# A change to a kernel

A Trainium2 kernel in raw Bass. Each change is traced through the code before it is run; then its result is given, and at the end why.

## The inputs

From the reference program:

~~~python
kernel_name = 'mk_xattn_ffn_d2_seqx_r4_8f49d8'
~~~

The reference program's inputs, by name, type and shape:

~~~text
x: float32 [8, 256, 256]
ctx_768: float32 [8, 256, 192]
mask_BxS_bf1: bool [8, 256]
mask_BxS2_bf1: bool [8, 256]
L0_xattn_Wq: float32 [256, 128]
L0_xattn_Wk: float32 [192, 128]
L0_xattn_Wv: float32 [192, 256]
L0_xattn_W_film_in: float32 [256, 512]
L0_xattn_b_film_in: float32 [512]
L0_xattn_W_film_out: float32 [256, 512]
L0_xattn_b_film_out: float32 [512]
L0_xattn_g_norm_in: float32 [256]
L0_xattn_b_norm_in: float32 [256]
L0_xattn_g_norm_out: float32 [256]
L0_xattn_b_norm_out: float32 [256]
L0_xattn_g_ffn: float32 [256]
L0_xattn_b_ffn: float32 [256]
L0_xattn_W1: float32 [256, 1024]
L0_xattn_b1: float32 [1024]
L0_xattn_W2: float32 [1024, 256]
L0_xattn_b2: float32 [256]
L0_xattn_log_dt: float32 [256]
L0_xattn_A_re: float32 [256, 64]
L0_xattn_A_im: float32 [256, 64]
L0_xattn_C_re: float32 [256, 64]
L0_xattn_C_im: float32 [256, 64]
L0_xattn_D_skip: float32 [256]
L0_xattn_mod_gate: float32 []
L0_ffn_q_nw: float32 [255, 256]
L0_ffn_q_nb: float32 [255]
L0_ffn_q_w1: float32 [256, 256, 16]
L0_ffn_q_b1: float32 [256, 16]
L0_ffn_q_w2: float32 [256, 16, 256]
L0_ffn_q_b2: float32 [256, 256]
L0_ffn_k_nw: float32 [255, 256]
L0_ffn_k_nb: float32 [255]
L0_ffn_k_w1: float32 [256, 256, 16]
L0_ffn_k_b1: float32 [256, 16]
L0_ffn_k_w2: float32 [256, 16, 256]
L0_ffn_k_b2: float32 [256, 256]
L0_ffn_v_nw: float32 [255, 256]
L0_ffn_v_nb: float32 [255]
L0_ffn_v_w1: float32 [256, 256, 16]
L0_ffn_v_b1: float32 [256, 16]
L0_ffn_v_w2: float32 [256, 16, 256]
L0_ffn_v_b2: float32 [256, 256]
L0_ffn_f_nw: float32 [255, 256]
L0_ffn_f_nb: float32 [255]
L0_ffn_f_w1: float32 [256, 256, 16]
L0_ffn_f_b1: float32 [256, 16]
L0_ffn_f_w2: float32 [256, 16, 256]
L0_ffn_f_b2: float32 [256, 256]
L1_xattn_wq: float32 [256, 256]
L1_xattn_bq: float32 [256]
L1_xattn_wk: float32 [192, 256]
L1_xattn_bk: float32 [256]
L1_xattn_wv: float32 [192, 256]
L1_xattn_bv: float32 [256]
L1_xattn_wo: float32 [256, 256]
L1_xattn_bo: float32 [256]
L1_ffn_router_w: float32 [256, 8]
L1_ffn_router_bias: float32 []
L1_ffn_gate_w: float32 [8, 256, 128]
L1_ffn_up_w: float32 [8, 256, 128]
L1_ffn_down_w: float32 [8, 128, 256]
L1_ffn_s_gate_w: float32 [256, 512]
L1_ffn_s_up_w: float32 [256, 512]
L1_ffn_s_down_w: float32 [512, 256]
~~~

## The kernel

This version passes the check below. Parts that the changes do not touch are left out, as marked.

~~~python
from contextlib import ExitStack
import numpy as np
import concourse.bass as bass
from concourse import mybir
ALU = mybir.AluOpType
ACT = mybir.ActivationFunctionType
AX_X = mybir.AxisListType.X
F32 = mybir.dt.float32
BF16 = mybir.dt.bfloat16
I32 = mybir.dt.int32
U8 = mybir.dt.uint8
P = 128
B = 8
S = 256
D = 256
# ... lines 16 to 18 left out
DC = D // P
NT = B * ST
H0, DH0, TOPK = 4, 32, 32
HID = 4 * D
HC = HID // P
# ... lines 24 to 28 left out
NN, NL, LW, DEPTH = 255, 256, 16, 8
# ... lines 30 to 40 left out
GL = 16
NG = NL // GL
GH = GL * LW
# ... lines 44 to 72 left out
    def __init__(self, eng, handle, turn=0, per=0):
# ... lines 74 to 78 left out
    def wait(self, n=None):
# ... lines 80 to 87 left out
class Core:
    def __init__(self, nc, ctx, dram):
        self.nc, self.ctx, self.dram, self.own = nc, ctx, dram, []
# ... lines 91 to 104 left out
    def sb(self, ctx, name, shape, dt=F32, side="left"):
        return ctx.enter_context(self.nc.sbuf_tensor(name, shape, dt, side=side))
# ... lines 107 to 110 left out
        for part, n in zip(parts, sizes):
# ... lines 112 to 121 left out
    def ps(self, ctx, name, shape, dt=F32):
        return ctx.enter_context(self.nc.psum_tensor(name, shape, dt))
# ... lines 124 to 129 left out
    def phase(self, stage, *args, **kwargs):
        self.own = []
        stage(self, *args, **kwargs)
        self.nc.clear_and_free_semaphores(self.own)
# ... lines 134 to 143 left out
class FirstWeights:
    LOADS, LATE = 16, 7
    def __init__(self, core, ctx):
        self.dram = core.dram
        def sb(name, shape, dt=F32):
            return core.sb(ctx, "a_" + name, shape, dt)
# ... lines 150 to 159 left out
        w1, b1 = sb("w1", [P, DC, HID]), sb("b1", [P, HC])
        w2 = sb("w2", [P, HC, D])
# ... lines 162 to 199 left out
def first_stage(core, ctx, kr, ki, weights, leaves, tokens):
    nc, dram = core.nc, core.dram
    R = H0 * ST
    HALF = R // 2
    HD = D // 2
    with ExitStack() as own:
        def sb(name, shape, dt=F32):
            return core.sb(own, name, shape, dt)
# ... lines 208 to 219 left out
        turn = sb("s4_turned_spectrum", [P, 2, D])
# ... lines 221 to 226 left out
        part = [part0, part1]
# ... lines 228 to 284 left out
        y_first, y_sb, y_ps = sig("a_y_first"), sig("a_y"), sig("a_y_ps")
        xt_pre, xt_sb = sig("a_xt_pre"), sig("a_xt")
        h_var, h_rs, h_sb = sig("a_h_var"), sig("a_h_rstd"), sig("a_h")
# ... lines 288 to 302 left out
        with nc.Block() as block:
# ... lines 304 to 331 left out
            def _(pool):
# ... lines 333 to 356 left out
                def film_gains():
# ... lines 358 to 369 left out
                    for n, at, add in ((0, 0, g_in), (0, D, b_in)):
                        here = film[n][unit, 0, at:at + D]
                        pool.tensor_tensor(here, here, add[unit], ALU.add).then_inc(film_set, 1)
                    here = film[1][unit, 0, 0:D]
                    pool.tensor_scalar(here, here, 1.0, None, ALU.add).then_inc(film_set, 1)
# ... lines 375 to 401 left out
                def block_products(m):
                    x, y, part = ([t[:, n].rearrange("p (j d) -> p j d", j=2) for n in range(k)]
                                  for t, k in ((spec, 2), (yspec, 2), (prod, 4)))
                    own = [t[:, 0:1].to_broadcast([P, 2, D]) for t in (kr, ki)]
# ... lines 406 to 413 left out
                    pool.tensor_tensor(y[1], part[2], part[3], ALU.add).then_inc(y_first.s, 1)
# ... lines 415 to 422 left out
                    pool.tensor_tensor(y[1][:, 1], y[1][:, 1], part[2][:, 0], ALU.add
                                       ).then_inc(y_sb.s, 1)
# ... lines 425 to 491 left out
            def _(act):
# ... lines 493 to 564 left out
                def projected(f):
                    reached(act, proj_ps, f)
                    released(act, score_ps, f)
                    own = slice(0, 2 if f < 2 else 1)
                    act.activation(qk[:, own], pB[:, own], ACT.Copy).then_inc(proj_sb.s, 1)
# ... lines 570 to 594 left out
                def step(i):
# ... lines 596 to 604 left out
                    if has(e):
# ... lines 606 to 610 left out
                        last.then_inc(h_sb.s, 1)
# ... lines 612 to 692 left out
                for t, ps in ((kr, pC), (ki, pH)):
                    act.activation(t[:], ps[:], ACT.Copy, scale=2.0).then_inc(spectrum_in, 1)
# ... lines 695 to 960 left out
            def _(pe):
# ... lines 962 to 1084 left out
                def step(i):
# ... lines 1086 to 1163 left out
                    if has(m):
# ... lines 1165 to 1176 left out
                        last.then_inc(y_ps.s, 1)
# ... lines 1178 to 1194 left out
def standard_factors(core, pool, do, out, hold, var, halves=None):
# ... lines 1196 to 1211 left out
    def __init__(self, core, ctx, name, kinds, tiles=ST, lasting=False):
        self.core, self.kinds, self.tiles = core, kinds, tiles
# ... lines 1214 to 1241 left out
UNITS = NT + NG8 - 1
# ... lines 1243 to 1251 left out
class Leaves:
# ... lines 1253 to 1256 left out
        self.unit_leaf = core.sb(ctx, "unit_leaf", [P, NG8])
# ... lines 1258 to 1265 left out
    def build(self, pool, do):
        do(pool.memset(self.path[:], 0.0))
        for level in range(DEPTH):
            nodes = 1 << level
            for c in range(1 if level < DEPTH - 1 else 2):
                for half, sign in enumerate((-1.0, 1.0)):
                    here = self.path[:, c, :].rearrange("p (a h i) -> p a h i", a=nodes, h=2)
                    here = here[:, :, half, :]
# ... lines 1274 to 1278 left out
        for h in range(2):
            here = self.table[:, h, 0:NG8]
# ... lines 1281 to 1291 left out
        here = self.bit[:]
# ... lines 1293 to 1295 left out
        do(pool.affine_select(out=here, in_=here, compare_op=ALU.is_ge, fill=0.0, base=WORD - 1,
# ... lines 1297 to 1304 left out
    def convert(self, dve, do):
# ... lines 1306 to 1316 left out
        do.mark(dve.tensor_copy(self.unit_leaf[:], units))
        do.mark(dve.tensor_tensor(self.bit[:], self.bit[:], self.power[:].bitcast(F32), ALU.mult))
    CONVERT_STEPS = 10
class GroupWeights:
    def __init__(self, core, ctx):
        self.w1 = core.sb(ctx, "leaf_w1", [P, DC, NG8 * P])
        self.w2 = core.sb(ctx, "leaf_w2", [P, NG8 * D])
# ... lines 1324 to 1329 left out
    def load_pair(self, sp, f, pair):
        at = (f * PAIRS8 + pair) * P
        rows = self.rows[at:at + P]
        for c in range(DC):
            sp.dma_start(self.w1[:, c, pair * GH:(pair + 1) * GH],
                         rows[:, c * GH:(c + 1) * GH]).then_inc(self.pair_in[pair], 16)
        sp.dma_start(self.w2[:, pair * 2 * D:(pair + 1) * 2 * D],
# ... lines 1337 to 1343 left out
class Places:
    def __init__(self, core, ctx, nf):
        self.groups = core.sb(ctx, f"groups{nf}", [P, nf, NT, NG8], BF16)
        self.earlier = core.sb(ctx, f"earlier_groups{nf}", [P, nf, NT + 1, NG8], BF16)
class Routing:
    NF = 3
    ITEMS = B + 2 * B
    def __init__(self, core, ctx, tokens, leaves, places, rows, nw, xnT, banks, spaces):
        self.core, self.tokens, self.leaves = core, tokens, leaves
        self.places, self.rows, self.nw, self.xnT = places, rows, nw, xnT
        def sb(n, shape, dt=F32):
            return core.sb(ctx, "r_" + n, shape, dt)
# ... lines 1356 to 1358 left out
        psX, psL, psS = banks
        self.psT = psX[0][:].rearrange("p (c s) -> p c s", c=DC)
        self.psG = psX[1][:, 0:ST * (NG8 + 1)].rearrange("p (t g) -> p t g", t=ST)
        self.psL, self.psS = ([b[:].rearrange("p (c s) -> p c s", c=2) for b in part]
                              for part in (psL, psS))
        self.loaded = [core.sem(f"r_loaded{f}") for f in range(self.NF)]
        (self.ready, self.var, self.rs, self.norm, self.T_ps, self.T_sb, self.L_ps, self.side_sb,
         self.S_ps, self.leaf_sb, self.G_ps, self.G_sb, self.routed, self.rows_out) = (
            core.sem("r_" + n) for n in ("ready", "var", "factor_out", "norm", "T_ps", "T_sb", "L_ps",
                                         "side_sb", "S_ps", "leaf_sb", "G_ps", "G_sb", "routed",
# ... lines 1369 to 1395 left out
    def act_find(self, act, n):
        act.wait_ge(self.S_ps, n + 1)
        if n >= 2:
            act.wait_ge(self.G_ps, n - 1)
        act.activation(self.leaf[n % 2][:], self.psS[n % 2], ACT.Relu, bias=self.leaves.margin[:]
                       ).then_inc(self.leaf_sb, 1)
    def act(self, act):
        self.act_turned(act, 0)
        for i in range(self.ITEMS + 1):
# ... lines 1405 to 1408 left out
    def dve_first(self, dve, do):
# ... lines 1410 to 1419 left out
        self.leaves.convert(dve, do)
# ... lines 1421 to 1446 left out
    def dve_take(self, dve, do, n):
        b, f = self.item(n)
        groups, earlier = self.places.groups, self.places.earlier
        dve.wait_ge(self.G_ps, n + 1)
        at = slice(b * ST, (b + 1) * ST)
        do.mark(dve.tensor_copy(groups[:, f, at, :], self.psG[:, :, 0:NG8]))
        dve.tensor_copy(self.rows[:, at, leaf_at(f)], self.psG[:, :, NG8]).then_inc(self.G_sb, 1)
        for t in range(b * ST, (b + 1) * ST):
            do.wait()
            last = dve.tensor_tensor(earlier[:, f, t + 1, :], earlier[:, f, t, :],
                                     groups[:, f, t, :], ALU.add)
# ... lines 1458 to 1483 left out
    def pe_follow(self, pe, n):
# ... lines 1485 to 1487 left out
        for h in range(2):
            for c, k in enumerate((P, self.MASKED)):
                last = pe.matmul(self.psS[n % 2][:, h, :],
                                 self.leaves.path[0:k, c, h * P:(h + 1) * P],
                                 self.side[n % 2][0:k, c, :], start=(c == 0), stop=(c == 1))
        last.then_inc(self.S_ps, 1)
    def pe_look_up(self, pe, n):
# ... lines 1495 to 1497 left out
        for t in range(ST):
            for h in range(2):
                last = pe.matmul(self.psG[:, t, :], self.leaf[n % 2][:, h, t * P:(t + 1) * P],
                                 self.leaves.table[:, h, :], start=(h == 0), stop=(h == 1))
        last.then_inc(self.G_ps, 1)
class LastBiases:
    def __init__(self, core, leaf_i, weights):
        self.core, self.leaf_i, self.weights = core, leaf_i, weights
        self.added = core.lasting_sem("last_biases_added")
    def add(self, pool, b):
        for t in range(b * ST, (b + 1) * ST):
            pool.indirect_dma_start(
                self.core.x[:, t, :], None, self.core.dram["group_b2"],
                bass.IndirectOffsetOnAxis(self.leaf_i[:, t, 3:4], 0),
# ... lines 1512 to 1515 left out
    def sync_ahead(self, sp):
        self.weights.load(sp)
# ... lines 1518 to 1529 left out
class RowsAhead:
    BATCHES = 4
    def __init__(self, core, ctx):
        self.core = core
# ... lines 1534 to 1537 left out
    def pool(self, pool, rest):
        for b in range(self.BATCHES):
            for n in range(2):
                if b:
                    pool.wait_ge(self.landed[b - 1][n], 16 * ST)
                for t in range(ST):
                    pool.indirect_dma_start(
                        self.rows[:, b, n, t, :], None, self.core.sorted_y[n],
                        bass.IndirectOffsetOnAxis(
                            self.core.back[:, n, b * ST + t:b * ST + t + 1], 0)
                        ).then_inc(self.landed[b][n], 16)
                    rest(pool)
def group_products(core, name, first, nf, leaves, weights, places, rows, beside, gelu=False,
# ... lines 1551 to 1556 stand in the diff
            return core.sb(own, f"{name}_{n}", shape, dt)
        run = [sb(f"start{n}", [P, NG8 // 2 + NG8]) for n in range(2)]
        reach, below = sb("reach", [P, NG8]), sb("below", [P, 2, NG8])
        passed, step = sb("passed", [P, 2]), sb("step", [P, nf])
        words = sb("words", [1, WORDS, nf], I32)
        slot = sb("slot", [P, nf, NT])
        token_i, leaf_row = (sb(n, [P, nf, NT], I32) for n in ("token_i", "row_leaf"))
        sorted_leaf = sb("sorted_leaf", [P, nf, NT])
# ... lines 1565 to 1570 left out
            "numbered", "found_ps", "found_in", "column_in"))
        xT, nw = core.shared(own, f"{name}_xT", [[DC + 1, NT * P]], [[3, DC, NN]])
        if nf > 1:
            ys = [sb("y", [P, NT * D]), ahead.space]
            xnT = ahead.space[:].rearrange("p (b c s) -> p b c s", b=B, c=DC)
        else:
# ... lines 1577 to 1585 stand in the diff
        counted, count_in, ranked, steps_at, words_ps, words_in = (
            core.sem(f"{name}_{n}") for n in ("counted", "count_in", "ranked", "steps_at", "words_ps",
                                              "words_in"))
        slots_in, chain = core.sem(name + "_slots_in"), core.sem(name + "_steps")
        tile_in = [core.sem(f"{name}_tile_in{n}") for n in range(RING)]
        seeded = [core.sem(f"{name}_seeded{t}") for t in range(NT)]
        stored = [[core.sem(f"{name}_stored{n}_{t}") for t in range(NT)] for n in range(min(nf, 2))]
        x_ps, x_sb, w_sb, h_ps, h_act, h_sb, y_ps, y_sb, blank = (
            core.sem(f"{name}_{n}") for n in ("x_ps", "x_sb", "w_sb", "h_ps", "h_act", "h_sb",
                                              "y_ps", "y_sb", "blank"))
        route = None
# ... lines 1597 to 1607 stand in the diff
            return min(t + NG8 - 1, UNITS - 1)
        def read_words(eng, f):
            eng.wait_ge(words_in, f + 1)
            return [eng.value_load(words[0:1, w, f:f + 1], min_val=0, max_val=(1 << WORD) - 1)
                    for w in range(WORDS)]
        LATER = 36
        def read_later(eng, found, f, u):
            if f == 0 and u == LATER:
                for k in range(1, nf):
                    found.append(read_words(eng, k))
        def next_group(eng, found, f, u, group):
            if u == 0:
                return 0
            at = u - 1
            bit = eng.alloc_register(f"{name}_bit{f}_{u}")
            here = eng.alloc_register(f"{name}_group{f}_{u}")
            eng.reg_alu(bit, found[f][at // WORD], at % WORD, ALU.logical_shift_right)
            eng.reg_alu(bit, bit, 1, ALU.bitwise_and)
            eng.reg_add(here, group, bit)
            return eng.snap(here, min_val=max(0, u - NT + 1), max_val=min(u, NG8 - 1))
        with nc.Block() as block:
            @block.gpsimd
            def _(pool):
                under_way, rest = [], Rests(core, own, name)
                def gather(f, t):
# ... lines 1633 to 1639 left out
                    under_way.append((tile_in[n % RING], 16 * (n // RING + 1)))
                    pool.indirect_dma_start(
                        xs[n % RING][:], None, core.rows_x if route else core.rows_f,
                        bass.IndirectOffsetOnAxis(token_i[:, f, t:t + 1], 0)
                        ).then_inc(tile_in[n % RING], 16)
                    rest(pool)
                def seed(f, t):
                    if f == 1 and t == 0:
                        pool.wait_ge(route.G_sb, route.ITEMS)
# ... lines 1649 to 1652 left out
                    under_way.append((seeded[t], 16 * (f + 1)))
                    pool.indirect_dma_start(
                        ys[f % 2][:, t * D:(t + 1) * D], None, core.dram["group_b2"],
                        bass.IndirectOffsetOnAxis(leaf_row[:, f, t:t + 1], 0)
# ... lines 1657 to 1660 left out
                if route:
                    route.pool(pool)
                    pool.wait_ge(route.rows_out, 16 * B)
# ... lines 1664 to 1666 left out
                    for f in range(1, nf):
# ... lines 1668 to 1673 left out
                    pool.wait_ge(slots_in, nf)
# ... lines 1675 to 1686 left out
            def _(sp):
                def store(f, t):
                    sp.wait_ge(y_sb, no(f, last_unit(t)) + 1)
                    sp.dma_start(core.sorted_y[first + f][t * P:(t + 1) * P, :],
                                 ys[f % 2][:, t * D:(t + 1) * D]).then_inc(stored[f % 2][t], 16)
                def pair(f, j):
                    sp.wait_ge(y_ps, no(f - 1, min(2 * j + NT + 1, UNITS)))
                    weights.load_pair(sp, first + f, j)
                if route:
                    route.sync(sp)
                    weights.load_biases(sp)
                    for j in range(PAIRS8):
                        weights.load_pair(sp, first, j)
                        if j % 2:
                            route.store(sp, j // 2)
                for f in range(nf):
                    if f + 1 < nf:
# ... lines 1704 to 1711 left out
                if not route:
# ... lines 1713 to 1715 left out
                for t in range(NT):
                    store(nf - 1, t)
                for n, part in enumerate(stored):
                    for t in range(NT):
                        sp.wait_ge(part[t], 16 * len(range(n, nf, 2)))
            @block.scalar
            def _(act):
                def turned(f, t):
                    n = f * NT + t
                    act.wait_ge(x_ps, n + 1)
                    if f:
                        act.wait_ge(y_ps, no(f - 1, last_unit(t)) + 1)
                    act.activation(xT[:, :, t * P:(t + 1) * P],
                                   psX[n % 2][:, 0:(DC + 1) * P].rearrange("p (c k) -> p c k",
                                                                           k=P), ACT.Copy
                                   ).then_inc(x_sb, 1)
                def fetch(f, u, g):
                    if u < NG8 and u % 2 == 0:
                        act.wait_ge(weights.pair_in[u // 2],
                                    weights.PAIR * (pair_base + f + 1))
                    n = no(f, u)
                    if n >= 3:
                        act.wait_ge(h_ps, n - 2)
                    act.activation(w1[n % 3][:], weights.w1[:, :, bass.ds(g * P, P)], ACT.Copy
                                   ).then_inc(w_sb, 1)
# ... lines 1741 to 1749 stand in the diff
                if route:
                    route.act(act)
# ... lines 1752 to 1773 stand in the diff
                LOW = NG8 // 2
                here = at[:].rearrange("p t g -> p (t g)")
                def starts(f, k):
                    if k == 0:
                        dve.wait_ge(counted, f + 1)
# ... lines 1779 to 1786 left out
                def steps(f, k):
                    if k == 0:
# ... lines 1789 to 1792 left out
                        do(dve.scalar_tensor_tensor(reach[:], reach[:], float(NT - 1),
                                                    leaves.group_no[:], ALU.min, ALU.add))
                    else:
                        for j in range(2):
                            do.mark(dve.tensor_scalar(below[:, j], reach[:],
                                                      leaves.row_no[:, j:j + 1], None, ALU.is_le))
# ... lines 1799 to 1802 left out
                def slots(f, k):
                    if k == 0:
                        dve.wait_ge(ranked, f + 1)
                        ranks = psZ if f else psY[0]
# ... lines 1807 to 1809 left out
                        do(dve.tensor_tensor(here, here, places.groups[:, f]
# ... lines 1811 to 1814 left out
                def pack(f):
                    dve.wait_ge(words_ps, f + 1)
                    dve.tensor_copy(words[0:1, :, f], (psZ if f else psX[0])[0:1, 0:WORDS]
                                    ).then_inc(words_in, 1)
                def rank_later(f, u):
                    if f or nf == 1:
# ... lines 1821 to 1849 left out
                def number_tokens():
                    dve.wait_ge(column_in, 1)
                    do.mark(dve.tensor_copy(column[:], column_i[:]))
                    do(dve.tensor_scalar(tile_no[:], leaves.token_no[:], leaves.row_no[:, 0:1],
                                         None, ALU.subtract))
                def locate(f, k):
                    tile, place = tile_row[:, 0], tile_row[:, 1]
                    if k == 0:
# ... lines 1858 to 1870 left out
                        do(dve.tensor_scalar(ids[:, :, 1], is_tile[:], leaves.row_no[:, 0:1], None,
# ... lines 1872 to 1880 left out
                def found_tokens(f):
                    dve.wait_ge(found_ps, f + 1)
                    found = psZ[:, 0:3 * NT].rearrange("p (k t) -> p k t", k=3)
                    do.mark(dve.tensor_copy(sorted_leaf[:, f], found[:, 2]))
                    do(dve.tensor_copy(tile_row[:, 0], found[:, 0]))
                    do.mark(dve.tensor_tensor(token_i[:, f], tile_row[:, 0], found[:, 1], ALU.add))
                    do.mark(dve.tensor_tensor(
                        leaf_row[:, f], sorted_leaf[:, f],
                        leaves.offset[:, first + f:first + f + 1].to_broadcast([P, NT]), ALU.add))
                    do.wait()
                    dve.tensor_copy(tile_row[:, 1, 0:1], tile_row[:, 0, 0:1]).then_inc(found_in, 1)
# ... lines 1892 to 1901 stand in the diff
                        return
                    dve.memset(ys[f % 2][:, t * D:(t + 1) * D], 0.0).then_inc(blank, 1)
                def add(f, u, g):
                    n = no(f, u)
                    dve.wait_ge(y_ps, n + 1)
                    if n:
                        dve.wait_ge(y_sb, n)
                    if nf == 1:
                        dve.wait_ge(blank, f * NT + tile_needed(u) + 1)
                    elif u < NT:
                        dve.wait_ge(seeded[u], 16 * (f + 1))
                    here = ys[f % 2][:, bass.ds(g * -D + u * D, D)]
                    dve.tensor_tensor(here, psY[n % 3][:, 0:D], here, ALU.add).then_inc(y_sb, 1)
                for r in run:
                    do(dve.memset(r[:], 0.0))
                if route:
                    route.dve_first(dve, do)
                    number_tokens()
                    for i in range(route.ITEMS + 2):
                        if i + 2 < B:
                            route.dve_normal(dve, i + 2)
                        if i < route.ITEMS:
                            route.dve_sides(dve, i)
                        if i >= 2:
                            route.dve_take(dve, do, i - 2)
# ... lines 1927 to 1962 left out
                        locate(0, k)
                    found_tokens(0)
                    for k in range(2):
                        steps(0, k)
                    pack(0)
# ... lines 1968 to 1982 stand in the diff
                    rank_later(f, u)
            @block.tensor
            def _(pe):
                def turn(f, t):
                    n = f * NT + t
                    if t == 0:
                        pe.wait_ge(found_in, f + 1)
                    pe.wait_ge(tile_in[n % RING], 16 * (n // RING + 1))
                    if n >= 2:
                        pe.wait_ge(x_sb, n - 1)
                    for c in range(DC):
                        pe.transpose(psX[n % 2][:, c * P:(c + 1) * P],
                                     xs[n % RING][:, c * P:(c + 1) * P], core.ident[:])
                    pe.transpose(psX[n % 2][:, DC * P:(DC + 1) * P],
                                 sorted_leaf[:, f, t:t + 1].to_broadcast([P, P]),
                                 core.ident[:]).then_inc(x_ps, 1)
                def hidden(f, u, g):
# ... lines 2000 to 2009 stand in the diff
                def output(f, u, g):
                    n = no(f, u)
# ... lines 2012 to 2018 stand in the diff
                        pe.wait_ge(route.routed, f + 1)
                    if f:
                        pe.wait_ge(found_in, f)
                    if f > 1:
                        pe.wait_ge(words_in, f)
                    pe.matmul(psZ[:, 0:NG8], core.ones_bf[:], places.earlier[:, f, NT, :],
                              start=True, stop=True).then_inc(counted, 1)
                def rank(f):
                    if f:
                        pe.wait_ge(count_in, f + 1)
                    out = psZ if f else psY[0]
                    pe.matmul(out[:], leaves.tri[:], places.groups[:, f].rearrange("p t g -> p (t g)"),
# ... lines 2031 to 2034 left out
                def words_of(f):
# ... lines 2036 to 2038 left out
                    elif route:
                        pe.wait_ge(route.T_sb, B)
                    out = psZ if f else psX[0]
                    for w in range(WORDS):
                        last = pe.matmul(out[0:1, w:w + 1], leaves.bit[:, w:w + 1], step[:, f:f + 1],
# ... lines 2044 to 2054 left out
                def rank_later(f, u):
                    if f or nf == 1:
# ... lines 2057 to 2069 left out
                if route:
                    route.pe_turn(pe, 0)
                    for i in range(route.ITEMS + 2):
                        if i + 1 < B:
                            route.pe_turn(pe, i + 1)
                        if i < route.ITEMS:
                            route.pe_logits(pe, i)
                        if 1 <= i <= route.ITEMS:
                            route.pe_follow(pe, i - 1)
# ... lines 2079 to 2081 left out
                        if i >= 2:
                            route.pe_look_up(pe, i - 2)
# ... lines 2084 to 2095 left out
                    words_of(0)
                found = [read_words(pe, 0)]
                if route:
                    pe.wait_ge(slots_in, 1)
                    pe.wait_ge(route.G_sb, route.ITEMS)
                    pe.wait_ge(route.leaf_sb, route.ITEMS)
# ... lines 2102 to 2122 stand in the diff
    nc, dram = core.nc, core.dram
    MASKED, SLOTS4 = 127, 4
    with ExitStack() as own:
        def sb(n, shape, dt=F32):
            return core.sb(own, "t_" + n, shape, dt)
# ... lines 2128 to 2136 left out
        psQ = [core.ps(own, f"t_psQ{n}", [P, DC, S]) for n in range(2)]
        psS = core.ps(own, "t_psS", [P, ST, S])
        psO, psY = core.ps(own, "t_psO", [P, ST, D]), core.ps(own, "t_psY", [P, DC, S])
        psL, psF = core.ps(own, "t_psL", [P, 2, S]), core.ps(own, "t_psF", [P, 2, S])
        psG = core.ps(own, "t_psG", [P, ST, NG8 + 1])
# ... lines 2142 to 2145 left out
        (s_ps, max_sb, p_sb, pT_ps, pT_sb, o_ps, y_sb, kept, yT_ps, yT_sb, l_ps, side_sb,
         f_ps, leaf_sb, g_ps, g_sb) = (
            core.sem("t_" + n) for n in ("s_ps", "max_sb", "p_sb", "pT_ps", "pT_sb",
                                         "o_ps", "y_sb", "y_kept", "yT_ps", "yT_sb", "l_ps",
                                         "side_sb", "f_ps", "leaf_sb", "g_ps", "g_sb"))
        mchain, ychain, cchain = (core.sem("t_dve_" + n) for n in ("max", "y", "count"))
        def landed(eng, b, n):
            if n < 2 and b < ahead.BATCHES:
                eng.wait_ge(ahead.landed[b][n], 16 * ST)
            else:
                for here in rows_in[b % SLOTS4][n]:
                    eng.wait_ge(here, 16 * (b // SLOTS4 + (n == 2)))
# ... lines 2158 to 2161 left out
        with nc.Block() as block:
            @block.sync
            def _(sp):
                def store(b):
                    sp.wait_ge(y_sb, b + 1)
# ... lines 2167 to 2174 left out
                for b in range(B):
                    for pair in range(2 * b, 2 * b + 2):
                        weights.load_pair(sp, 3, pair)
# ... lines 2178 to 2182 left out
            def _(pool):
                under_way, rest = [], Rests(core, own, "t")
                def fetch(b, n):
                    for t in range(ST):
                        if len(under_way) >= UNDER_WAY:
                            pool.wait_ge(*under_way[-UNDER_WAY])
                        here = rows_in[b % SLOTS4][n][t]
                        pool.indirect_dma_start(
                            rows_of(b, n)(t), None, core.sorted_y[n],
                            bass.IndirectOffsetOnAxis(
                                core.back[:, n, b * ST + t:b * ST + t + 1], 0)
                            ).then_inc(here, 16)
                        under_way.append((here, 16 * (b // SLOTS4 + (n == 2))))
                        rest(pool)
                for b in range(ahead.BATCHES):
                    fetch(b, 2)
                for b in range(ahead.BATCHES, B):
                    for n in range(2):
                        fetch(b, n)
                    pool.wait_ge(o_ps, b - SLOTS4 + 1)
                    fetch(b, 2)
            @block.scalar
            def _(act):
                def turned(b, n):
                    act.wait_ge(qk_ps[n], b + 1)
                    if b:
                        act.wait_ge(s_ps, b)
                    act.activation(qkT[n][:], psQ[n][:], ACT.Copy).then_inc(qk_sb[n], 1)
# ... lines 2211 to 2217 left out
                def y_turned(b):
# ... lines 2219 to 2221 left out
                    act.activation(yT[:], psY[:], ACT.Copy).then_inc(yT_sb, 1)
                def find(b):
# ... lines 2224 to 2226 left out
                    act.activation(leaf[:], psF[:], ACT.Relu, bias=leaves.margin[:]
                                   ).then_inc(leaf_sb, 1)
                for k in range(B + 3):
# ... lines 2230 to 2232 left out
                    if a < B:
                        turned(a, 0)
                    if 0 <= c < B:
                        y_turned(c)
                    if a < B:
                        turned(a, 1)
                        weigh(a)
            @block.vector
            def _(dve):
# ... lines 2242 to 2250 left out
                def result(b):
# ... lines 2252 to 2254 left out
                    for t in range(ST):
                        here = rows[:, b * ST + t, 0:D]
                        last = dve.scalar_tensor_tensor(here, psO[:, t, :],
                                                        share[b % 2][:, t:t + 1], here,
                                                        ALU.mult, ALU.add)
                    last.then_inc(y_sb, 1)
                    do.end()
                def keep(b):
                    dve.wait_ge(y_sb, b + 1)
# ... lines 2264 to 2279 left out
                def take(b):
# ... lines 2281 to 2283 left out
                    dve.tensor_tensor(leaf_i[:, at, 3], psG[:, :, NG8],
                                      leaves.offset[:, 3:4].to_broadcast([P, ST]), ALU.add)
                    do.mark(dve.tensor_copy(places.groups[:, 0, at, :], psG[:, :, 0:NG8]))
                    dve.tensor_copy(rows[:, at, leaf_at(3)], psG[:, :, NG8]).then_inc(g_sb, 1)
                    for t in range(b * ST, (b + 1) * ST):
                        do.wait()
                        do.mark(dve.tensor_tensor(places.earlier[:, 0, t + 1, :],
                                                  places.earlier[:, 0, t, :],
                                                  places.groups[:, 0, t, :], ALU.add))
# ... lines 2293 to 2314 left out
            def _(pe):
# ... lines 2316 to 2321 left out
                def turn(b, n):
                    landed(pe, b, n)
                    if b:
                        pe.wait_ge(qk_sb[n], b)
                    transposes(psQ[n], rows_of(b, n)).then_inc(qk_ps[n], 1)
# ... lines 2327 to 2339 left out
                def values(b):
                    pe.wait_ge(pT_sb, b + 1)
                    landed(pe, b, 2)
                    if b:
                        pe.wait_ge(y_sb, b)
# ... lines 2345 to 2350 left out
                def turn_y(b):
                    pe.wait_ge(y_sb, b + 1)
                    if b:
                        pe.wait_ge(yT_sb, b)
                    transposes(psY, lambda t: rows[:, b * ST + t, 0:D]).then_inc(yT_ps, 1)
# ... lines 2356 to 2364 left out
                def follow(b):
# ... lines 2366 to 2368 left out
                    for h in range(2):
                        for c, k in enumerate((P, MASKED)):
                            last = pe.matmul(psF[:, h, :], leaves.path[0:k, c, h * P:(h + 1) * P],
# ... lines 2372 to 2414 left out
        def sb(n, shape):
            return core.sb(ctx, "c_" + n, shape, side="right")
# ... lines 2417 to 2444 left out
def second_attention(core, weights, last, ahead, moe_front):
    nc, dram = core.nc, core.dram
    QK_SLOTS = 3
    with ExitStack() as own:
        def sb(n, shape, dt=F32):
            return core.sb(own, "c_" + n, shape, dt)
# ... lines 2451 to 2465 left out
        psY = [core.ps(own, f"c_psY{n}", [P, 2, S]) for n in range(4)]
# ... lines 2467 to 2944 left out
MT = 4
# ... lines 2946 to 2952 left out
        def sb(n, shape, dt=F32):
            return core.sb(ctx, "m_" + n, shape, dt)
# ... lines 2955 to 2982 left out
        self.core = core
# ... lines 2984 to 3010 left out
def moe(core, weights, front):
    nc, dram = core.nc, core.dram
    TURNS = B * S // MS
    with ExitStack() as own:
        def sb(n, shape, dt=F32):
            return core.sb(own, "m_" + n, shape, dt)
# ... lines 3017 to 3029 left out
        psX = core.ps(own, "m_psX", [P, MT, D])
        sig = core.flag
        norm, t_ps, t_sb = front.norm, front.t_ps, front.t_sb
        r_ps, cen, exps, weights, shared, out_sb = (
# ... lines 3034 to 3040 left out
        with nc.Block() as block:
            @block.sync
            def _(sp):
                with sp.Fori(0, TURNS) as i:
                    reached(sp, out_sb, i)
                    sp.dma_start(out[:, bass.ds(i * MT, MT), :], acc[:]).then_inc(stored, 16)
# ... lines 3047 to 3074 left out
            def _(dve):
# ... lines 3076 to 3082 left out
                def router_weights(do, i):
# ... lines 3084 to 3105 left out
                    dve.tensor_tensor(wt[:], wt[:], total[:].unsqueeze(2).to_broadcast(e8),
                                      ALU.mult).then_inc(weights.s, 1)
# ... lines 3108 to 3203 left out
def program(nc, dram):
    with ExitStack() as ctx:
        core = Core(nc, ctx, dram)
        leaf_i = core.sb(ctx, "leaf_rows", [P, NT, 4], I32)
        with ExitStack() as tables:
            leaves = Leaves(core, tables)
            tokens = TokenFactors(core, tables)
            with ExitStack() as first:
                kr = core.sb(first, "kernel_re", [P, 2, D])
                ki = core.sb(first, "kernel_im", [P, 2, D])
                weights = FirstWeights(core, first)
                core.phase(first_stage, first, kr, ki, weights, leaves, tokens)
            with ExitStack() as ffn:
                weights = GroupWeights(core, ffn)
# ... lines 3218 to 3234 left out
def _layout(inputs):
# ... lines 3236 to 3245 left out
    for f in "qkvf":
        w1 = a.pop(f"L0_ffn_{f}_w1").reshape(NG, GL, DC, P, LW).transpose(0, 3, 2, 1, 4)
        b1 = a.pop(f"L0_ffn_{f}_b1").reshape(NG, GH // P, P).transpose(0, 2, 1)
        w2 = a.pop(f"L0_ffn_{f}_w2").reshape(NG, GH // P, P, D).transpose(0, 2, 1, 3)
# ... lines 3250 to 3303 left out
~~~

## The check

Each version is built for the chip and then run in the instruction-level simulator with its race detector on. The run must end, and the outputs must be finite and agree with the reference within bounds. A version can fail by a data race, a semaphore race, a deadlock, NaN or inf, wrong values, a read of memory that it has not written, or a refusal by the build. The simulator fills memory that was never written with NaN and refuses most reads of bytes that still belong to an earlier tile.

## Change 1, to the kernel above

~~~diff
--- before.py
+++ after.py
@@ -1551,6 +1551,7 @@
                    tokens=None, ahead=None):
     nc = core.nc
     RING = 11 if nf > 1 else NT
+    DEEP = 4
     HALF_K = 0.5 * (P - 1)
     with ExitStack() as own:
         def sb(n, shape, dt=F32):
@@ -1577,9 +1578,8 @@
             ys, xnT = [sb("y", [P, NT * D])], None
         at = sb("at", [P, NT, NG8])
         w1 = [sb(f"w1_{n}", [P, DC, P]) for n in range(3)]
-        acts = sb("act", [P, 2, P])
-        act_h = [acts[:, n] for n in range(2)]
-        hT = [sb(f"hT{n}", [P, P]) for n in range(2)]
+        acts = sb("act", [P, DEEP, P])
+        hT = [acts[:, n] for n in range(DEEP)]
         psX, psH = ([core.ps(own, f"{name}_ps{w}{n}", [P, 512]) for n in range(2)] for w in "XH")
         psY = [core.ps(own, f"{name}_psY{n}", [P, 512]) for n in range(3)]
         psZ = core.ps(own, f"{name}_psZ", [P, 512])
@@ -1597,11 +1597,13 @@
         if tokens:
             route = Routing(core, own, tokens, leaves, places, rows, nw, xnT,
                             (psX, psH, psY[1:3]),
-                            [part[:].bitcast(BF16) for part in (*w1, acts)])
+                            [w[:].bitcast(BF16) for w in w1] + [acts[:, 0:2].bitcast(BF16)])
         pair_base = weights.loads
         weights.loads += nf
         def no(f, u):
             return f * UNITS + u
+        def hidden_at(n):
+            return psH[n % 2][:, n % DEEP // 2 * P:(n % DEEP // 2 + 1) * P]
         def tile_needed(u):
             return min(u, NT - 1)
         def last_unit(t):
@@ -1741,9 +1743,9 @@
                 def activate(f, u, g):
                     n = no(f, u)
                     act.wait_ge(h_ps, n + 1)
-                    if n >= 2:
-                        act.wait_ge(h_sb, n - 1)
-                    act.activation(act_h[n % 2][:], psH[n % 2][:, 0:P],
+                    if n >= DEEP:
+                        act.wait_ge(y_ps, n - DEEP + 1)
+                    act.activation(hT[n % DEEP], hidden_at(n),
                                    ACT.Gelu if gelu else ACT.Relu,
                                    bias=weights.b1[:, first + f, bass.ds(g, 1)]
                                    ).then_inc(h_act, 1)
@@ -1752,22 +1754,25 @@
                 act.wait_ge(weights.b1_in, 16 * 4)
                 found = [read_words(act, 0)]
                 groups = [next_group(act, found, 0, 0, 0)]
-                groups.append(next_group(act, found, 0, 1, groups[0]))
-                fetch(0, 0, groups[0])
-                fetch(0, 1, groups[1])
-                for t in range(3):
+                for u in range(1, 3):
+                    groups.append(next_group(act, found, 0, u, groups[u - 1]))
+                for u in range(3):
+                    if route and u == 2:
+                        act.wait_ge(route.G_ps, route.ITEMS)
+                    fetch(0, u, groups[u])
+                for t in range(4):
                     turned(0, t)
                 order = [(f, u) for f in range(nf) for u in range(UNITS)]
                 for n, (f, u) in enumerate(order):
                     read_later(act, found, f, u)
-                    if n + 2 < len(order):
-                        groups.append(next_group(act, found, *order[n + 2], groups[n + 1]))
-                        fetch(*order[n + 2], groups[n + 2])
+                    if n + 3 < len(order):
+                        groups.append(next_group(act, found, *order[n + 3], groups[n + 2]))
+                        fetch(*order[n + 3], groups[n + 3])
                     activate(f, u, groups[n])
-                    if u + 3 < NT:
-                        turned(f, u + 3)
-                    elif u + 3 >= UNITS and f + 1 < nf:
-                        turned(f + 1, u + 3 - UNITS)
+                    if u + 4 < NT:
+                        turned(f, u + 4)
+                    elif u + 4 >= UNITS and f + 1 < nf:
+                        turned(f + 1, u + 4 - UNITS)
             @block.vector
             def _(dve):
                 do = Chain(dve, chain)
@@ -1892,10 +1897,8 @@
                 def leaf_only(f, u, g):
                     n = no(f, u)
                     dve.wait_ge(h_act, n + 1)
-                    if n >= 2:
-                        dve.wait_ge(y_ps, n - 1)
-                    dve.scalar_tensor_tensor(hT[n % 2][:], xT[:, DC, bass.ds(g * -P + u * P, P)],
-                                             leaves.unit_leaf[:, bass.ds(g, 1)], act_h[n % 2][:],
+                    dve.scalar_tensor_tensor(hT[n % DEEP], xT[:, DC, bass.ds(g * -P + u * P, P)],
+                                             leaves.unit_leaf[:, bass.ds(g, 1)], hT[n % DEEP],
                                              ALU.is_equal, ALU.mult).then_inc(h_sb, 1)
                 def clear(f, t):
                     if nf > 1:
@@ -1968,15 +1971,17 @@
                 found = [read_words(dve, 0)]
                 for t in range(3):
                     clear(0, t)
-                g = next_group(dve, found, 0, 0, 0)
-                leaf_only(0, 0, g)
+                groups = [next_group(dve, found, 0, 0, 0)]
+                groups.append(next_group(dve, found, 0, 1, groups[0]))
+                for u in range(2):
+                    leaf_only(0, u, groups[u])
                 order = [(f, u) for f in range(nf) for u in range(UNITS)]
                 for n, (f, u) in enumerate(order):
-                    now = g
+                    now = groups[n]
                     read_later(dve, found, f, u)
-                    if n + 1 < len(order):
-                        g = next_group(dve, found, *order[n + 1], now)
-                        leaf_only(*order[n + 1], g)
+                    if n + 2 < len(order):
+                        groups.append(next_group(dve, found, *order[n + 2], groups[n + 1]))
+                        leaf_only(*order[n + 2], groups[n + 2])
                     if nf == 1 and u + 3 < NT:
                         clear(f, u + 3)
                     add(f, u, now)
@@ -2000,10 +2005,10 @@
                     n = no(f, u)
                     pe.wait_ge(x_sb, f * NT + tile_needed(u) + 1)
                     pe.wait_ge(w_sb, n + 1)
-                    if n >= 2:
-                        pe.wait_ge(h_act, n - 1)
+                    if n >= DEEP:
+                        pe.wait_ge(h_act, n - DEEP + 1)
                     for c in range(DC):
-                        last = pe.matmul(psH[n % 2][:, 0:P], w1[n % 3][:, c, :],
+                        last = pe.matmul(hidden_at(n), w1[n % 3][:, c, :],
                                          xT[:, c, bass.ds(g * -P + u * P, P)], start=(c == 0),
                                          stop=(c == DC - 1))
                     last.then_inc(h_ps, 1)
@@ -2012,7 +2017,7 @@
                     pe.wait_ge(h_sb, n + 1)
                     if n >= 3:
                         pe.wait_ge(y_sb, n - 2)
-                    pe.matmul(psY[n % 3][:, 0:D], hT[n % 2][:], weights.w2[:, bass.ds(g * D, D)],
+                    pe.matmul(psY[n % 3][:, 0:D], hT[n % DEEP], weights.w2[:, bass.ds(g * D, D)],
                               start=True, stop=True).then_inc(y_ps, 1)
                 def count(f):
                     if route:
@@ -2102,21 +2107,21 @@
                     pe.wait_ge(route.side_sb, route.ITEMS)
                 order = [(f, u) for f in range(nf) for u in range(UNITS)]
                 groups = [next_group(pe, found, 0, 0, 0)]
-                groups.append(next_group(pe, found, 0, 1, groups[0]))
+                for u in range(1, 3):
+                    groups.append(next_group(pe, found, 0, u, groups[u - 1]))
                 turn(0, 0)
-                turn(0, 1)
-                hidden(0, 0, groups[0])
-                turn(0, 2)
-                hidden(0, 1, groups[1])
+                for u in range(3):
+                    turn(0, u + 1)
+                    hidden(0, u, groups[u])
                 for n, (f, u) in enumerate(order):
-                    if u + 3 < NT:
-                        turn(f, u + 3)
-                    elif u + 3 >= UNITS and f + 1 < nf:
-                        turn(f + 1, u + 3 - UNITS)
+                    if u + 4 < NT:
+                        turn(f, u + 4)
+                    elif u + 4 >= UNITS and f + 1 < nf:
+                        turn(f + 1, u + 4 - UNITS)
                     read_later(pe, found, f, u)
-                    if n + 2 < len(order):
-                        groups.append(next_group(pe, found, *order[n + 2], groups[n + 1]))
-                        hidden(*order[n + 2], groups[n + 2])
+                    if n + 3 < len(order):
+                        groups.append(next_group(pe, found, *order[n + 3], groups[n + 2]))
+                        hidden(*order[n + 3], groups[n + 3])
                     output(f, u, groups[n])
                     rank_later(f, u)
 def token_attention(core, leaves, weights, places, rows, leaf_i, ahead):
~~~

### Trace

1. The hunks in order.
- `DEEP = 4` is added.
- `acts` becomes `[P, DEEP, P]`. `act_h` and the two `hT` tiles go, and `hT[n]` is now a slice of `acts`.
- `Routing` gets `acts[:, 0:2].bitcast(BF16)` in place of all of `acts`.
- `hidden_at(n)` puts unit n in bank `psH[n % 2]`, columns `n % 4 // 2 * P` onward.
- `activate` writes `hT[n % 4]` and waits on `y_ps` in place of `h_sb`.
- The ACT prologue fetches three units (with a `G_ps` wait at u 2) and turns four tiles. Its loop looks 3 units and 4 tiles ahead.
- `leaf_only` works in place on `hT` and drops its `y_ps` wait.
- The DVE loop runs two units ahead.
- `hidden` waits `h_act` at `n - DEEP + 1`.
- `output` reads `hT[n % 4]`.
- The PE prologue and loop go one unit and one tile further ahead.

2. Space. Before, `acts` took 2·128·4 = 1024 bytes and the two `hT` tiles 1024. Now `acts` takes 2048, so nothing grows. psX 2, psH 2, psY 3 and psZ 1 remain 8 banks. `hidden_at` ends at column 256 at most, inside one 2 KiB bank.

3. Is `hT[n % 4]` rewritten too early? `activate(4)` waits `y_ps >= 1`, so `output(0)` has read slot 0. `activate(50)` waits `y_ps >= 47`, so `output(46)` is done, and 46 % 4 = 50 % 4 = 2. `output` waits `h_sb`, so DVE's use of the slot also precedes the rewrite. The wait `act.wait_ge(y_ps, n - DEEP + 1)` closes it.

4. Is `leaf_only` legal in place? Output and in1 are the same fp32 slice, element for element. It has two SBUF tensor inputs, and both start at partition 0. With two sources the 2-port split does not apply. It waits `h_act >= n + 1`, so the slot is written. `output` waits `h_sb >= n + 1` before it reads. Closed.

5. What of the routing views? `acts[:, 0:2]` has the old extent, 128 × 2 × 128 fp32, so the BF16 view keeps its shape. Slots 0 and 1 are overwritten by `activate(0)` and `activate(1)`, which wait for `hidden`. PE issues `hidden` after its waits on `G_sb`, `leaf_sb` and `side_sb` at ITEMS = 24. The new early fetch into `w1[2]` waits `G_ps >= 24`, by which point every table lookup has read its leaf operand. Which view holds what is left out, but either reader is covered for `w1[2]` and `acts`.

6. Can the pipeline deadlock at the start? PE runs turn 0, turn 1, hidden 0, turn 2, hidden 1, turn 3, hidden 2. ACT runs fetch 0, 1, 2 and turned 0 to 3. `turn(2)` needs `x_sb >= 1` and `turn(3)` needs `x_sb >= 2`; ACT supplies both in that order. `hidden(2)` needs `x_sb >= 3` and `w_sb >= 3`. DVE then takes `leaf_only(0)` and `leaf_only(1)`, whose activations are ACT's iterations 0 and 1. ACT's iteration 0 first does `fetch(3)`, which needs `h_ps >= 1`. No cycle.

7. A middle trip, n = 10.
- PE does turn 14 (needs `x_sb >= 13`), hidden 13 (needs `w_sb >= 14`, `x_sb >= 14` and `h_act >= 10`), then output 10 (`h_sb >= 11`, `y_sb >= 8`).
- ACT does fetch 13 (`h_ps >= 11`), activate 10 (`y_ps >= 7`) and turned 14.
- DVE does leaf_only 12 (`h_act >= 13`), then add 10.
- Activate 12 needs `y_ps >= 9`, hence output 8, hence `h_sb >= 9` and `y_sb >= 6`; DVE has passed both.
No cycle here either.

8. The boundary f 0 to f 1. UNITS is `NT + NG8 - 1` with NT = 16. `NL` = 256 leaves and the 8-leaf groups give NG8 = 32, so UNITS = 47. PE turns tile 0 of f 1 at u 43. ACT's `turned(1, 0)` waits `y_ps >= last_unit(0) + 1 = 32`, and by u 43 output 31 is long issued. `turned(1, 3)` at u 46 needs output 34. The words for k ≥ 1 are read at u 36, while f 1 is first looked up at u 44 (ACT, PE) or 45 (DVE). The pool's gather pacing and the later ranking are left out; nothing printed makes the extra tile circular. At the last trips the guard `n + 3 < len(order)` stops the lookahead.

9. Is `w1[n % 3]` still safe with three fetches ahead? `fetch(n + 3)` waits `h_ps >= n + 1`, which is `hidden(n)`, the previous user of the slot. PE issued it three iterations before. Closed.

10. Now the psH banks. `hidden(n)` writes bank n % 2. Unit 1 is bank 1, columns 0:128; unit 3 is bank 1, columns 128:256. Bytes are reused only every four units: `hidden(4)` waits `h_act >= 1`, so `activate(0)` is done with them. By bytes the slots are safe. Does anything keep `hidden(3)`, a PE write of bank 1, away from `activate(1)`, an ACT read of bank 1?

11. The waits ahead of `hidden(3)`, which is issued at PE iteration 0, are as follows.
- The `h_act` wait is absent, since 3 < DEEP.
- `w_sb >= 4` is `fetch(3)`, issued on ACT before `activate(0)`.
- `x_sb >= 4` is `turned(0, 3)`, in the ACT prologue.
- `turn(4)` before it needs `x_sb >= 3`.
None of these follows `activate(1)`. In the other direction `activate(1)` waits `h_ps >= 2`, which is `hidden(1)` and not `hidden(3)`. Its `fetch(4)` predecessor also asks only `h_ps >= 2`. The pair is unordered both ways.

12. In a middle trip, `hidden(13)` has `h_act >= 10` (activate 9), `w_sb >= 14` (fetch 13, ahead of activate 10) and `output(9)` before it, which implies activate 9. `x_sb >= 14` is `turned(13)`, placed right after activate 9. The bank's other reader is `activate(11)`, which needs only `h_ps >= 12` and `y_ps >= 8`. It is again unordered with `hidden(13)`. The old wait was `h_act >= n - 1`, here 12, exactly activate 11; that ordering is gone.

13. Do disjoint columns excuse it? The Trainium skill's PSUM page says that a TensorE write and a ScalarE read in one bank × quadrant collide even at disjoint columns, and that the hardware does not arbitrate. All 128 partitions are used by both, so every quadrant is shared. The page's rule is to guard by bank and not by address. Timing could separate them in a given run, because activate 10, turned 14 and fetch 14 lie between fetch 13 and activate 11. That is distance and not an order; PE also has turn 14 ahead of hidden 13.

14. The `start=(c == 0)` flag. The first matmul of `hidden(13)` clears the written bits of bank 1, but unit 11's group is closed by then, because PE finishes matmuls in program order. Data stays, so unit 11's values are unhurt by the flag. Closed.

15. Weighing. Slots, weights, space, routing views and wait cycles close. The one open fault is that `hidden(n + 2)` writes the bank that `activate(n)` reads, with no wait between them, from unit 1 and unit 3 on. The collision depends on overlap, or on the detector counting unordered bank use. If only bytes are compared, the version passes. The forecast is a PSUM bank conflict, reported as a data race.

Verdict before the run: it fails with a data race (chance of passing: 41 in 100).

### Result

The version failed with a data race.

~~~text
PsumBankConflict: PSUM bank conflict (core 0): Activation READ(gq_psH0) and the earlier PE WRITE(gq_psH0) both use PSUM bank 2, partitions 0-31, and nothing orders them: the earlier instruction is PE instruction #1374 and engine Activation is only synchronized with PE instructions through #1372.
Prior Instruction I-14347 :  PE Matmult out=[dt.float32@gq_psH0_set+128:[[512, 128], [1, 128]]] in=[dt.float32@gq_xT_set:R[PE_tmp_14345][[6144, 128], [1, 128]], dt.float32@gq_w1_2_set+128:[[256, 128], [1, 128]]] start_tensor_calc=False stop_tensor_calc=True tile_size=(128, 128) tile_position=(0, 0)  update:S[gq_h_ps]++1
Current Instruction I-5971 : ACT Activation wait:S[gq_h_ps]>=1 out=[dt.float32@gq_act_set:[[512, 128], [1, 128]]] in=[dt.float32@gq_psH0_set:[[512, 128], [1, 128]], dt.float32@leaf_b1_set:[[128, 128], [1, 1]], 1, 0] func=ActivationFunctionType.Relu  update:S[gq_h_act]++1
~~~

## Trying a fix

Steps 10 to 12 found this fault. The message shows its first instance: PE #1374 is `hidden(2)`, writing gq_psH0 from column 128; the Activation is `activate(0)`, whose h_ps>=1 covers PE only through #1372. `hidden` must wait for the bank's previous reader, `activate(n - 2)`.

~~~diff
--- before.py
+++ after.py
@@ -2006,6 +2006,6 @@
                     pe.wait_ge(x_sb, f * NT + tile_needed(u) + 1)
                     pe.wait_ge(w_sb, n + 1)
-                    if n >= DEEP:
-                        pe.wait_ge(h_act, n - DEEP + 1)
+                    if n >= 2:
+                        pe.wait_ge(h_act, n - 1)
                     for c in range(DC):
                         last = pe.matmul(hidden_at(n), w1[n % 3][:, c, :],
~~~

`hidden(2)` now follows `activate(0)`, which needs only `hidden(0)`, four turned tiles and `fetch(3)`; `turn(0, 3)` already precedes `hidden(2)`. Later, `hidden(n + 3)` waits for `activate(n + 1)`, whose predecessors `turned(n + 4)` and `output(n - 3)` have PE work issued earlier. No cycle appears, and no space changes. The four `hT` slots and the lookahead stay. The remaining risk is left-out ranking or gather pacing at the earlier turns around u 43. Chance of passing: 86 in 100.

The patched version passed the check.

The run confirms that the restored wait closes the conflict and that no left-out pacing deadlocks, in the simulator; it was not run on a chip. It cures the fault, giving up the looser `h_act` wait; the alternating columns now gain nothing. "covers PE only through #1372" is wrong: `h_ps >= 1` covers `hidden(0)`, and likely `turned(0, 3)` reaches #1372. "needs only" omits waits such as `act.wait_ge(route.G_ps, route.ITEMS)`.

## Why change 1 failed

The deciding rule is the Trainium skill's PSUM page and the message: different engines in one bank and quadrant must be ordered, even at disjoint columns. Before the change, `pe.wait_ge(h_act, n - 1)` in `hidden` made each rewrite of a bank wait for its previous reader. On a chip an overlap raises `PSUM_COLLISION` and can corrupt the read; whether these two would overlap there was not tested.

The trace in hindsight. The forecast was right. Steps 10 to 13 decided it and hold.

Step 15 is false in "from unit 1 and unit 3 on": the first pair is units 0 and 2, already in PE's prologue. Steps 11 and 12 examined later pairs and skipped this one.

The result settles the open doubt in step 15: the checker counts the bank and not only bytes. Step 5 rested partly on left-out Routing view assignments, and step 8 on left-out gather pacing; the patched version keeps the views and the four-tile lookahead and passed in the simulator.

To carry over. When a deeper pipeline packs more units into the columns of one PSUM bank, check that every TensorE write is still ordered, one way or the other, with each ScalarE or VectorE access to that bank and quadrant, starting with the prologue units. Disjoint columns do not replace that order.
